# A change to a kernel

A Trainium2 kernel in raw Bass. Each change is traced through the code before it is run; then its result is given, and at the end why.

## The inputs

From the reference program:

~~~python
kernel_name = 'mk_seq_postln_d1_jaxref_r4_6c9aba'
~~~

The reference program's inputs, by name, type and shape:

~~~text
L0_attn_x: float32 [1, 4096, 256]
L0_attn_Wq: float32 [256, 256]
L0_attn_bq: float32 [256]
L0_attn_Wk: float32 [256, 64]
L0_attn_bk: float32 [64]
L0_attn_Wv: float32 [256, 64]
L0_attn_bv: float32 [64]
L0_attn_Wo: float32 [256, 256]
L0_attn_bo: float32 [256]
L0_ffn_W_r: float32 [256, 256]
L0_ffn_W_k: float32 [256, 256]
L0_ffn_W_v: float32 [256, 256]
L0_ffn_mu_r: float32 [256]
L0_ffn_mu_k: float32 [256]
~~~

## The kernel

This version passes the check below. Parts that the changes do not touch are left out, as marked.

~~~python
from contextlib import ExitStack
import concourse.bass as bass
from concourse import mybir
F32 = mybir.dt.float32
BF16 = mybir.dt.bfloat16
ALU = mybir.AluOpType
ACT = mybir.ActivationFunctionType
AX_X = mybir.AxisListType.X
P = 128
HEADS = 16
GROUPS = 4
HPG = HEADS // GROUPS
WINDOW = 128
BLK = 128
SUB = 32
NSUB = BLK // SUB
TILE_KEYS = WINDOW + SUB
SB_BLKS = 4
SB = SB_BLKS * BLK
# ... lines 20 to 28 left out
VCOL = 32
# ... lines 30 to 32 left out
def attention_channel_mix(nc, x_nat, x_feat, w_first, w_rest, out):
    S, D = out.shape[1], out.shape[2]
    DH = D // HEADS
    DKV = GROUPS * DH
    DC = D // P
    NBLK = S // BLK
    NSB = S // SB
    QCH = D // P
# ... lines 41 to 43 left out
    assert 2 * DKV == P and ROWS == 96 and NBLK % SB_BLKS == 0 and NSB % 2 == 0
    N_COLS = NCH + 2 * DC
    MU_COL = NCH
    assert QCH * 2 == HPG and GROUPS * SUB == BLK
    out_blk = out.rearrange("b (t p) d -> (b t) p d", p=BLK)
    q_dram = nc.dram_tensor("q_parts", [2, PARTS, SB_BLKS, QCH, P, BLK], BF16, kind="Internal").ap()
# ... lines 50 to 53 left out
    with ExitStack() as ctx:
        def sb(name, shape, dt=F32):
            return ctx.enter_context(nc.sbuf_tensor(name, shape, dt))
# ... lines 57 to 66 left out
        first = sb("first", [P, N_COLS + DC * NCH * P])
        small_cols = first[:, 0:N_COLS]
        wqkv = first[:, N_COLS:].rearrange("p (c n) -> p c n", c=DC)
        rest_w = sb("rest_w", [P, D + DC * D + 3 * DC * D])
        bo_b = rest_w[:, 0:D]
        wo = rest_w[:, D:D + DC * D].rearrange("p (c n) -> p c n", c=DC)
        w_t = rest_w[:, D + DC * D:].rearrange("p (w c n) -> p w c n", w=3, c=DC)
        minus_half = sb("minus_half", [P, 1])
        warm = sb("warm", [P, 1])
        x_in = sb("x_in", [P, 2, SB_BLKS, D])
        x_bo = sb("x_bo", [P, 2, SB_BLKS, D])
        x_t = sb("x_t", [P, 2, DC, SB])
        kv_proj = sb("kv_proj", [P, SB])
        rest = sb("rest", [P, NCH, SB])
        parts = sb("parts", [P, NCH, PARTS, SB], BF16)
        qs = sb("qs", [P, 2, SB_BLKS, HPG, GROUPS, BLK], BF16)
        ks = sb("ks", [P, 2, GROUPS, WINDOW + SB], BF16)
        vals = sb("vals", [P, 2, SB_BLKS, GROUPS, VCOL])
# ... lines 85 to 88 left out
        probs = sb("probs", [P, 2, NSCORE, HPG * BLK])
        att_t = sb("att_t", [P, HPG * BLK])
        recip = sb("recip", [P, HEADS])
        att = sb("att", [P, D])
        att_c = sb("att_c", [P, DC, BLK])
        y1 = sb("y1", [P, D])
        stats1 = sb("stats1", [P, 6])
        mv1 = sb("mv1", [P, 2])
# ... lines 97 to 104 stand in the diff
        relu_k = sb("relu_k", [P, DC, BLK])
        act_k = sb("act_k", [P, DC, BLK])
        gated = sb("gated", [P, D])
        y2 = sb("y2", [P, D])
        stats2 = sb("stats2", [P, 6])
        mv2 = sb("mv2", [P, 2])
        var2 = sb("var2", [P, 1])
        rstd2 = sb("rstd2", [P, 1])
        shift2 = sb("shift2", [P, 1])
        out_t = sb("out_t", [P, 2, D])
# ... lines 115 to 118 left out
        gen1 = bank("gen1")
# ... lines 120 to 123 left out
        s_zero = sem("s_zero")
# ... lines 125 to 127 left out
        s_xbo = sem("s_xbo")
# ... lines 129 to 155 left out
        s_att_c = sem("s_att_c")
        s_wo_ps = sem("s_wo_ps")
        s_y1 = sem("s_y1")
        s_ln1 = sem("s_ln1")
        s_rstd1 = sem("s_rstd1")
        s_shift1 = sem("s_shift1")
        s_x2 = sem("s_x2")
        s_x2tr = sem("s_x2tr")
        s_x2t = sem("s_x2t")
        s_x2p = sem("s_x2p")
        s_diff = sem("s_diff")
        s_mix = sem("s_mix")
        s_r = sem("s_r")
        s_k = sem("s_k")
        s_tanh = sem("s_tanh")
        s_relu = sem("s_relu")
        s_act_k = sem("s_act_k")
        s_v = sem("s_v")
        s_gated = sem("s_gated")
        s_y2 = sem("s_y2")
        s_ln2 = sem("s_ln2")
        s_rstd2 = sem("s_rstd2")
        s_shift2 = sem("s_shift2")
        s_out = sem("s_out")
        s_store = [sem("s_store0"), sem("s_store1")]
        def later(t, n):
# ... lines 182 to 189 stand in the diff
            if isinstance(t, int) and t == 0:
                return i // 2 + 1
            return t * NSCORE - NSCORE // 2 + i + 1
        def max_bank(t, j, i):
            if j in THREE_BANKS and later(t, 1):
                return (max_ps[0], max_ps[1], proj_ps)[i % 3]
            return max_ps[i % 2]
        block = ctx.enter_context(nc.Block())
        def run(eng, start, step, tail=None):
            def superblock(s, par, left=2):
                for j in range(SB_BLKS):
                    step(s, j, par, project=left > 0, coming=left > 1, maxima=left > 0 or j < SB_BLKS - 1,
                         scores=True)
            start()
            superblock(0, 0)
            for s in range(1, NSB - 3):
# ... lines 206 to 212 stand in the diff
        def behind(t, j, scores, n):
            return later(t, n) and (scores or j - n < SB_BLKS)
        @block.sync
        def _(sp):
            def load_x(s, par):
                if later(s, 2):
                    sp.wait_ge(s_proj, (s - 1) * NCH)
                    sp.nop(nofuse=True)
                sp.dma_start(x_t[:, par], x_feat[s]).then_inc(s_xt[par], 16)
                if later(s, 2):
                    sp.wait_ge(s_xbo, s - 1)
                    sp.nop(nofuse=True)
                sp.dma_start(x_in[:, par], x_nat[s]).then_inc(s_x[par], 16)
            def spill_q(s, par, m):
                sp.wait_ge(s_lo, s * NCH + m + 2)
                sp.nop(nofuse=True)
                for a in range(PARTS):
                    sp.dma_start(q_dram[par, a, :, m].rearrange("j p t -> p j t"),
                                 parts[:, 1 + m, a, :].rearrange("p (j t) -> p j t", t=BLK)).then_inc(s_spill_q, 16)
            def spill_k(s):
                sp.wait_ge(s_lo, s * NCH + 1)
                sp.nop(nofuse=True)
                sp.dma_start(k_dram[:, :, bass.ds(s * SB, SB)].rearrange("a p t -> p a t"),
                             parts[0:DKV, 0]).then_inc(s_spill_k, 16)
            def stack_q(s, par, rep):
                if rep == 0:
                    sp.wait_ge(s_spill_q, s * SPILLS + SPILLS)
                    sp.nop(nofuse=True)
                    if later(s, 2):
                        sp.wait_ge(s_score, scored(s * SB_BLKS - SB_BLKS - 1, NSCORE - 1))
# ... lines 243 to 246 left out
            def stack_k(s, par, rep):
# ... lines 248 to 251 left out
                if not later(s, 1):
                    sp.dma_start(ks[rep * DH:(rep + 1) * DH, par, :, WINDOW:], src[:, :, 0:SB]).then_inc(s_stack, 16)
                else:
                    sp.dma_start(ks[rep * DH:(rep + 1) * DH, par],
                                 src[:, :, bass.ds(s * SB - WINDOW, WINDOW + SB)]).then_inc(s_stack, 16)
# ... lines 257 to 262 left out
            def store(t, buf):
                sp.wait_ge(s_out, t + 1)
                sp.nop(nofuse=True)
                sp.dma_start(out_blk[t], out_t[:, buf]).then_inc(s_store[buf], 16)
# ... lines 267 to 278 left out
            def step(s, j, par, project, coming, maxima, scores):
                t = s * SB_BLKS + j
                if project and j == 2:
# ... lines 282 to 285 left out
                if project and j == 0:
# ... lines 287 to 289 left out
                if project and j == 1:
                    spill_q(s + 1, 1 - par, 1)
                if maxima:
                    max_in(t + 1, *at(j, par, 1))
                if project and j == 0:
                    spill_q(s + 1, 1 - par, 0)
                    for rep in range(3):
                        stack_k(s + 1, 1 - par, rep)
# ... lines 298 to 305 stand in the diff
                    sp.nop(nofuse=True)
            run(sp, start, step, tail)
        @block.gpsimd
        def _(pool):
            def x_plus_bo(s, par):
                if later(s, 2):
                    pool.wait_ge(s_y1, (s - 1) * SB_BLKS)
                pool.wait_ge(s_x[par], loaded(s, par))
                nc.gpsimd.tensor_tensor(x_bo[:, par], x_in[:, par],
                                        bo_b.unsqueeze(1).to_broadcast([P, SB_BLKS, D]), ALU.add).then_inc(s_xbo, 1)
# ... lines 316 to 318 left out
            def mask(t, i, buf):
                pool.wait_ge(s_exp, scored(t, i))
                pool.nop(nofuse=True)
                v = probs[:, buf, i].rearrange("p (h q) -> p h q", q=BLK)
                sign = 1 if i % 2 else -1
                nc.gpsimd.affine_select(out=v, in_=v, compare_op=ALU.is_ge if i % 2 else ALU.is_gt, fill=0.0,
                                        base=0, pattern=[[0, HPG], [sign, BLK]],
                                        channel_multiplier=-sign).then_inc(s_prob, 1)
            def rstd(u, var, mv, out_, shift, ready, done, shifted):
                pool.wait_ge(ready, u * 3 + 3)
                nc.gpsimd.tensor_tensor(out_[:, :], var[:, :], minus_half[:, :], ALU.pow).then_inc(done, 1)
                pool.wait_ge(done, u + 1)
                nc.gpsimd.tensor_scalar(shift[:, :], mv[:, 0:1], out_[:, 0:1], -1.0, ALU.mult,
                                        ALU.mult).then_inc(shifted, 1)
# ... lines 333 to 355 left out
                pool.wait_ge(s_restw, 16)
                x_plus_bo(0, 0)
                for m in range(NCH):
                    low_part(0, m)
                x_plus_bo(1, 1)
                for m in range(NCH):
                    low_part(1, m)
# ... lines 363 to 389 stand in the diff
                if ahead and j == 0:
# ... lines 391 to 401 stand in the diff
                if ahead and j == 0:
                    low_part(s + 1, 2)
            run(pool, start, step)
        @block.scalar
        def _(act):
            def high_part(s, m, ps=None):
                act.wait_ge(s_proj, s * NCH + m + 1)
                if later(s, 1):
                    if m:
                        act.wait_ge(s_spill_q, s * SPILLS)
                    else:
                        act.wait_ge(s_spill_k, s * 16)
                nc.scalar.activation(parts[:, m, 0], (ps or proj_ps)[:, 0:SB], ACT.Identity,
                                     bias=small_cols[:, m:m + 1]).then_inc(s_hi, 1)
                if m == 0:
                    if later(s, 1):
                        act.wait_ge(s_vtr, s)
                    nc.scalar.activation(kv_proj[:, :], (ps or proj_ps)[:, 0:SB], ACT.Identity,
                                         bias=small_cols[:, 0:1]).then_inc(s_pcp, 1)
            def middle_part(s, m):
                act.wait_ge(s_rest, s * NCH + m + 1)
                nc.scalar.copy(parts[:, m, 1], rest[:, m]).then_inc(s_mid, 1)
            def exps(t, i, buf):
                act.wait_ge(s_score, scored(t, i))
                if i <= 1 and later(t, 2):
                    act.wait_ge(s_av, t - 1)
                nc.scalar.activation(probs[:, buf, i], score_ps[i % 2][:, :], ACT.Exp, scale=SCALE).then_inc(s_exp, 1)
            def start():
# ... lines 430 to 433 left out
                for m in range(NCH):
                    high_part(0, m, (proj_ps, max_ps[0], max_ps[1])[m])
                    if m:
                        middle_part(0, m - 1)
                middle_part(0, NCH - 1)
                high_part(1, 0)
                middle_part(1, 0)
                high_part(1, 1)
                middle_part(1, 1)
                high_part(1, 2)
                middle_part(1, 2)
# ... lines 445 to 529 stand in the diff
        @block.vector
        def _(dve):
            def rest_part(s, m, ps=None):
                dve.wait_ge(s_hi, s * NCH + m + 1)
                if m == 0:
                    dve.wait_ge(s_pcp, s + 1)
                if later(s, 1):
                    dve.wait_ge(s_lo, s * NCH - NCH + m + 1)
                nc.vector.scalar_tensor_tensor(out=rest[:, m], in0=(ps or proj_ps)[:, 0:SB],
                                               scalar=small_cols[:, m:m + 1], in1=parts[:, m, 0],
                                               op0=ALU.add, op1=ALU.subtract).then_inc(s_rest, 1)
            def val_copy(s, par):
                dve.wait_ge(s_vtr, s + 1)
                if later(s, 2):
                    dve.wait_ge(s_av, s * SB_BLKS - 3)
                nc.vector.tensor_copy(vals[:, par, :, :, 0:DH],
                                      proj_ps[:, 0:SB].rearrange("p (j x g d) -> p j x g d", x=2, g=GROUPS, d=DH)[:, :, 1]
                                      ).then_inc(s_val, 1)
            def tile_q(t, s, j, par):
                if j == 0:
                    dve.wait_ge(s_stack, s * STACKS + STACKS)
                nc.vector.tensor_copy(q_tiles[:, j % 2].rearrange("r n (h q) -> r n h q", q=SUB),
                                      qs[0:ROWS, par, j].rearrange("r h g (n q) -> r (g n) h q", q=SUB)
                                      ).then_inc(s_tiles, 1)
            def tile_max(t, j, i):
                n = min(TPB, NTILE - TPB * i)
                dve.wait_ge(s_maxsc, t * NMAXB + i + 1)
                nc.vector.tensor_reduce(neg_max[:, TPB * i:TPB * i + n],
                                        max_bank(t, j, i)[:, 0:n * TILE_KEYS].rearrange("p (n k) -> p n k", k=TILE_KEYS),
                                        AX_X, ALU.max, negate=True).then_inc(s_max, 1)
# ... lines 560 to 568 left out
            def moments(u, y, y_done, stats, mv, var, done):
                dve.wait_ge(y_done, u + 1)
                nc.vector.bn_stats(stats[:, :], y[:, :]).then_inc(done, 1)
                dve.wait_ge(done, u * 3 + 1)
                dve.nop(nofuse=True)
                nc.vector.bn_aggr(mv[:, :], stats[:, :]).then_inc(done, 1)
                dve.wait_ge(done, u * 3 + 2)
                nc.vector.tensor_scalar(var[:, :], mv[:, 1:2], EPS, None, ALU.add).then_inc(done, 1)
            def start():
                nc.vector.memset(ks[ROWS:P], 1.0).then_inc(s_zero, 1)
# ... lines 579 to 585 stand in the diff
                nc.vector.tensor_copy(ident_b[:, :], ident[:, :]).then_inc(s_masks, 1)
                for m in range(NCH):
                    rest_part(0, m, (proj_ps, max_ps[0], max_ps[1])[m])
                val_copy(0, 0)
                dve.wait_ge(s_const, 5 + 3 * HPG)
                for n in range(TPB):
                    nc.vector.tensor_copy(edge_mask[:, n], edge_f[:, :, :]).then_inc(s_masks, 1)
# ... lines 593 to 595 left out
                tile_q(0, 0, 0, 0)
                tile_q(1, 0, 1, 0)
                for i in range(NMAXB):
                    tile_max(0, 0, i)
                turn_max(0, 0)
                rest_part(1, 2)
                val_copy(1, 1)
# ... lines 603 to 685 stand in the diff
                    val_copy(s + 1, 1 - par)
                if ahead and j == 0:
                    rest_part(s + 1, 2)
            run(dve, start, step)
        @block.tensor
        def _(pe):
            def project_chunk(s, m, par, ps=None):
                if m == 0:
                    pe.wait_ge(s_xt[par], loaded(s, par))
                    if later(s, 1):
                        pe.wait_ge(s_val, s)
                    if later(s, 2):
                        pe.wait_ge(s_max, (s - 1) * SB_BLKS * NMAXB)
                elif ps is None:
                    pe.wait_ge(s_rest, s * NCH + m)
                    if m == 1:
                        pe.wait_ge(s_pcp, s + 1)
                    if m == 1 and later(s, 2):
                        pe.wait_ge(s_max, ((s - 1) * SB_BLKS + 2) * NMAXB)
                for c in range(DC):
                    ins = nc.tensor.matmul((ps or proj_ps)[:, 0:SB], wqkv[:, c, m * P:(m + 1) * P], x_t[:, par, c],
                                           start=(c == 0), stop=(c == DC - 1))
                ins.then_inc(s_proj, 1)
            def v_turn(s):
                pe.wait_ge(s_pcp, s + 1)
                pe.wait_ge(s_rest, s * NCH + (NCH if later(s, 1) else 1))
                if later(s, 2):
                    pe.wait_ge(s_max, ((s - 1) * SB_BLKS + 3) * NMAXB)
                for b in range(SB_BLKS):
                    ins = nc.tensor.transpose(proj_ps[:, b * BLK:(b + 1) * BLK],
                                              kv_proj[:, b * BLK:(b + 1) * BLK], ident[:, :])
                ins.then_inc(s_vtr, 1)
            def max_scores(t, j, par, i, s=0, project=False):
                if i == 0:
                    pe.wait_ge(s_tiles, t + 1)
                    if later(t, 1):
                        pe.wait_ge(s_max, t * NMAXB - 1)
                elif i == 1:
                    if later(t, 1):
                        pe.wait_ge(s_max, t * NMAXB)
                elif j in THREE_BANKS and later(t, 1):
                    if i == 2:
                        if project and later(s, 1) and j == 1:
                            pe.wait_ge(s_rest, s * NCH + NCH + 1)
                            pe.wait_ge(s_pcp, s + 2)
                        elif project and later(s, 1) and j == 2:
                            pe.wait_ge(s_rest, s * NCH + 2 * NCH)
                        else:
                            pe.wait_ge(s_val, s + 2 if project else s + 1)
                    elif i > 2:
                        pe.wait_ge(s_max, t * NMAXB + i - 2)
                elif i >= 2:
                    pe.wait_ge(s_max, t * NMAXB + i - 1)
                tiles = range(TPB * i, min(TPB * (i + 1), NTILE))
                out_ps = max_bank(t, j, i)[:, 0:len(tiles) * TILE_KEYS]
                if later(t, 1):
                    edges = out_ps.rearrange("p (n e k) -> p n e k", n=len(tiles), k=SUB)[:, :, 0::TILE_KEYS // SUB - 1, :]
                    nc.tensor.matmul(edges, ident_b[:, :], edge_mask[:, 0:len(tiles)], start=True, stop=False,
                                     skip_group_check=True)
                for k, tile in enumerate(tiles):
                    g, n = tile // NSUB, tile % NSUB
                    dst = out_ps[:, k * TILE_KEYS:(k + 1) * TILE_KEYS]
                    if not later(t, 1):
                        nc.tensor.matmul(dst, ident_b[:, :], first_mask[:, n], start=(k == 0), stop=False,
                                         skip_group_check=True)
                    k0 = j * BLK + n * SUB
                    ins = nc.tensor.matmul(dst, q_tiles[:, j % 2, tile],
                                           ks[0:ROWS, par, g, k0:k0 + TILE_KEYS], start=False,
                                           stop=(k == len(tiles) - 1), skip_group_check=True)
                ins.then_inc(s_maxsc, 1)
            def score(t, j, par, i):
                g = i // 2
                if i == 0 or (i == 1 and not later(t, 1)):
                    pe.wait_ge(s_maxin, t * MAX_IN + MAX_IN)
                if later(t, 1):
                    pe.wait_ge(s_exp, scored(t, i) - 2)
                elif i > 1:
                    pe.wait_ge(s_exp, scored(t, i) - 1)
                k0 = j * BLK + (WINDOW if i % 2 else 0)
                nc.tensor.matmul(score_ps[i % 2][:, :].rearrange("p (h q) -> p h q", q=BLK),
                                 ks[0:ROWS + MPARTS, par, g, k0:k0 + BLK], qs[0:ROWS + MPARTS, par, j, :, g, :],
                                 start=True, stop=True).then_inc(s_score, 1)
            def values(t, j, par, half):
                if half == 0:
                    pe.wait_ge(s_prob, scored(t, NSCORE - 1))
                    if later(t, 1):
                        pe.wait_ge(s_att_c, t)
                jk, pk = at(j, par, half - 1)
                if half or later(t, 1):
                    for g in range(GROUPS):
                        ins = nc.tensor.matmul(av_ps[g * VCOL:(g + 1) * VCOL, :], vals[:, pk, jk, g, :],
                                               probs[:, j % 2, 2 * g + half], start=(half == 0 or not later(t, 1)),
                                               stop=(half == 1), skip_group_check=True)
                if half:
                    ins.then_inc(s_av, 1)
            def start():
                pe.wait_ge(s_first, 16)
                for m in range(NCH):
                    project_chunk(0, m, 0, (proj_ps, max_ps[0], max_ps[1])[m])
                pe.wait_ge(s_ident, 1)
                v_turn(0)
                for m in range(QCH):
                    project_chunk(1, m, 1)
                pe.wait_ge(s_zero, 5)
                pe.wait_ge(s_masks, 2 + TPB)
                for i in range(NMAXB):
                    max_scores(0, 0, 0, i)
                    if i == 1:
                        project_chunk(1, QCH, 1)
                v_turn(1)
                pe.wait_ge(s_restw, 16)
# ... lines 797 to 816 stand in the diff
                    pe.wait_ge(s_att_t, t)
                    for h in range(HPG):
                        ins = nc.tensor.transpose(av_ps[:, h * P:(h + 1) * P], att_t[:, h * BLK:(h + 1) * BLK],
                                                  ident[:, :])
                    ins.then_inc(s_atr, 1)
                def turn_attention():
                    pe.wait_ge(s_att, t)
                    for c in range(DC):
# ... lines 825 to 850 stand in the diff
                    ins.then_inc(s_wo_ps, 1)
# ... lines 852 to 904 stand in the diff
def _columns(a, n):
    return a.reshape(n, P).T
def kernel(**inputs):
    import numpy as np
    import concourse.bacc as bacc
    from concourse.bass_utils import run_bass_kernel_spmd
    def given(name):
        return np.asarray(inputs[name])
    x = given("L0_attn_x")
    B, S, D = x.shape
    DH = D // HEADS
    NSB, DC = B * S // SB, D // P
    x_nat = x.reshape(NSB, SB_BLKS, P, D).transpose(0, 2, 1, 3)
    x_feat = x.reshape(NSB, SB, DC, P).transpose(0, 3, 2, 1)
# ... lines 919 to 924 left out
    w_first = np.concatenate([_columns(cols, cols.size // P)]
                             + [wqkv[c * P:(c + 1) * P] for c in range(DC)], axis=1)
    halves = [given("L0_attn_Wo")] + [given(n).T for n in ("L0_ffn_W_r", "L0_ffn_W_k", "L0_ffn_W_v")]
    w_rest = np.concatenate([np.broadcast_to(given("L0_attn_bo"), (P, D))]
                            + [w[c * P:(c + 1) * P] for w in halves for c in range(DC)], axis=1)
# ... lines 930 to 938 left out
~~~

## The check

Each version is built for the chip and then run in the instruction-level simulator with its race detector on. The run must end, and the outputs must be finite and agree with the reference within bounds. A version can fail by a data race, a semaphore race, a deadlock, NaN or inf, wrong values, a read of memory that it has not written, or a refusal by the build. The simulator fills memory that was never written with NaN and refuses most reads of bytes that still belong to an earlier tile.

## Change 1, to the kernel above

~~~diff
--- before.py
+++ after.py
@@ -97,8 +97,8 @@
         var1 = sb("var1", [P, 1])
         rstd1 = sb("rstd1", [P, 1])
         shift1 = sb("shift1", [P, 1])
-        x2 = sb("x2", [P, 2, D])
-        x2_t = sb("x2_t", [P, 2, DC, 1 + BLK])
+        x2 = sb("x2", [P, 3, D])
+        x2_t = sb("x2_t", [P, DC, 1 + SB])
         diff = sb("diff", [P, DC, BLK])
         mix = sb("mix", [P, 2, DC, BLK])
         tanh_r = sb("tanh_r", [P, D])
@@ -182,8 +182,6 @@
             return not isinstance(t, int) or t >= n
         def at(j, par, d):
             return (j + d) % SB_BLKS, par ^ ((j + d) // SB_BLKS & 1)
-        def stored(s, j):
-            return s * (16 * SB_BLKS // 2) + 16 * ((j - 5) // 2 + 1) + 1
         def loaded(s, par):
             return s * 8 + 16 - 8 * par
         def scored(t, i):
@@ -206,7 +204,7 @@
                 superblock(s, s % 2)
             for left in (2, 1, 0):
                 superblock(NSB - 1 - left, (NSB - 1 - left) % 2, left)
-            for j in range(SB_BLKS, SB_BLKS + 3):
+            for j in range(SB_BLKS, SB_BLKS + 4):
                 step(NSB - 1, j, 1, project=False, coming=False, maxima=False, scores=False)
             if tail:
                 tail()
@@ -298,8 +296,8 @@
                 if project and j == 1:
                     for rep in range(3):
                         stack_q(s + 1, 1 - par, rep)
-                if behind(t, j, scores, 3):
-                    store(t - 3, (j - 3) % 2)
+                if behind(t, j, scores, 4):
+                    store(t - 4, j % 2)
             def tail():
                 for buf in range(2):
                     sp.wait_ge(s_store[buf], 16 * (NBLK // 2) + 1)
@@ -363,27 +361,29 @@
             def step(s, j, par, project, coming, maxima, scores):
                 t = s * SB_BLKS + j
                 ahead = project and later(s, 1)
-                f2, f3 = (behind(t, j, scores, n) for n in (2, 3))
-                u2 = (j - 2) % 2
-                def difference():
-                    pool.wait_ge(s_x2t, t - 1)
-                    if later(t, 3):
-                        pool.wait_ge(s_x2p, t - 2)
-                    nc.gpsimd.tensor_tensor(diff[:, :, :], x2_t[:, u2, :, 1:], x2_t[:, u2, :, 0:BLK],
+                f2, f3, f4 = (behind(t, j, scores, n) for n in (2, 3, 4))
+                def difference(u):
+                    pool.wait_ge(s_x2t, u + 1)
+                    if u:
+                        pool.wait_ge(s_mix, u * 4)
+                    if u and u % SB_BLKS == 0:
+                        pool.wait_ge(s_x2p, u // SB_BLKS)
+                    k0 = u % SB_BLKS * BLK
+                    nc.gpsimd.tensor_tensor(diff[:, :, :], x2_t[:, :, k0 + 1:k0 + 1 + BLK], x2_t[:, :, k0:k0 + BLK],
                                             ALU.subtract).then_inc(s_diff, 1)
-                if scores and later(t, 1):
+                if f3:
+                    difference(t - 3)
+                if scores and t:
                     mask(t, 0, j % 2)
+                if scores:
+                    mask(t, 1, j % 2)
+                if scores and t:
+                    mask(t, 2, j % 2)
                 if f2:
                     rstd(t - 2, var1, mv1, rstd1, shift1, s_ln1, s_rstd1, s_shift1)
                 if scores:
-                    mask(t, 1, j % 2)
-                if scores and later(t, 1):
-                    mask(t, 2, j % 2)
-                if f2:
-                    difference()
-                if scores:
                     mask(t, 3, j % 2)
-                if scores and later(t, 1):
+                if scores and t:
                     mask(t, 4, j % 2)
                 if coming and j == 3:
                     low_part(s + 2, 0)
@@ -391,11 +391,11 @@
                     low_part(s + 1, 1)
                 if scores:
                     mask(t, 5, j % 2)
-                if f3:
-                    rstd(t - 3, var2, mv2, rstd2, shift2, s_ln2, s_rstd2, s_shift2)
+                if f4:
+                    rstd(t - 4, var2, mv2, rstd2, shift2, s_ln2, s_rstd2, s_shift2)
                 if ahead and j == 2:
                     x_plus_bo(s + 1, 1 - par)
-                if scores and later(t, 1):
+                if scores and t:
                     mask(t, 6, j % 2)
                 if scores:
                     mask(t, 7, j % 2)
@@ -445,85 +445,85 @@
             def step(s, j, par, project, coming, maxima, scores):
                 t = s * SB_BLKS + j
                 ahead = project and later(s, 1)
-                f1, f2, f3 = (behind(t, j, scores, n) for n in (1, 2, 3))
-                u2, u3 = (j - 2) % 2, (j - 3) % 2
-                def first_norm():
-                    act.wait_ge(s_shift1, t - 1)
-                    if later(t, 4):
-                        act.wait_ge(s_x2tr, t - 3)
-                        act.wait_ge(s_y2, t - 3)
-                    nc.scalar.activation(x2[:, u2], y1[:, :], ACT.Identity, bias=shift1[:, 0:1],
-                                         scale=rstd1[:, 0:1]).then_inc(s_x2, 1)
-                def second_norm():
-                    act.wait_ge(s_shift2, t - 2)
-                    if later(t, 5):
-                        act.wait_ge(s_store[u3], stored(s, j))
-                    nc.scalar.activation(out_t[:, u3], y2[:, :], ACT.Identity, bias=shift2[:, 0:1],
-                                         scale=rstd2[:, 0:1]).then_inc(s_out, 1)
+                f1, f2, f3, f4 = (behind(t, j, scores, n) for n in (1, 2, 3, 4))
                 def att_t_copy():
                     act.wait_ge(s_av, t)
                     nc.scalar.copy(att_t[:, :], av_ps[:, :]).then_inc(s_att_t, 1)
-                def x2_t_copy():
-                    act.wait_ge(s_x2tr, t - 1)
-                    if later(t, 4):
-                        act.wait_ge(s_mix, (t - 3) * 4)
-                    nc.scalar.copy(x2_t[:, (j - 2) % 2, :, 1:],
-                                   gen1[:, 0:DC * BLK].rearrange("p (c q) -> p c q", q=BLK)).then_inc(s_x2t, 1)
                 def att_c_copy():
                     act.wait_ge(s_ctr, t)
                     nc.scalar.copy(att_c[:, :, :],
                                    av_ps[:, 0:D].rearrange("p (c q) -> p c q", q=BLK)).then_inc(s_att_c, 1)
-                def tanh():
-                    act.wait_ge(s_r, t - 1)
+                def first_norm(u):
+                    act.wait_ge(s_shift1, u + 1)
+                    if u >= 3:
+                        act.wait_ge(s_x2tr, u - 2)
+                        act.wait_ge(s_y2, u - 2)
+                    nc.scalar.activation(x2[:, u % 3], y1[:, :], ACT.Identity, bias=shift1[:, 0:1],
+                                         scale=rstd1[:, 0:1]).then_inc(s_x2, 1)
+                def x2_t_copy(u):
+                    act.wait_ge(s_x2tr, u + 1)
+                    if u >= SB_BLKS:
+                        act.wait_ge(s_mix, (u - 2) * 4)
+                    k0 = 1 + u % SB_BLKS * BLK
+                    nc.scalar.copy(x2_t[:, :, k0:k0 + BLK],
+                                   gen1[:, 0:DC * BLK].rearrange("p (c q) -> p c q", q=BLK)).then_inc(s_x2t, 1)
+                def tanh(u):
+                    act.wait_ge(s_r, u + 1)
                     nc.scalar.activation(tanh_r[:, :], gen0[:, 0:D], ACT.Tanh, scale=0.5).then_inc(s_tanh, 1)
-                def relu():
-                    act.wait_ge(s_k, t - 1)
+                def relu(u):
+                    act.wait_ge(s_k, u + 1)
                     nc.scalar.activation(relu_k[:, :, :], gen0[:, 0:DC * BLK].rearrange("p (c q) -> p c q", q=BLK),
                                          ACT.Relu).then_inc(s_relu, 1)
-                def square():
-                    act.wait_ge(s_relu, t - 1)
+                def square(u):
+                    act.wait_ge(s_relu, u + 1)
                     nc.scalar.activation(act_k[:, :, :], relu_k[:, :, :], ACT.Square).then_inc(s_act_k, 1)
-                if scores and later(t, 1):
+                def second_norm(u):
+                    act.wait_ge(s_shift2, u + 1)
+                    if u >= 2:
+                        act.wait_ge(s_store[u % 2], 16 * (u // 2) + 1)
+                    nc.scalar.activation(out_t[:, u % 2], y2[:, :], ACT.Identity, bias=shift2[:, 0:1],
+                                         scale=rstd2[:, 0:1]).then_inc(s_out, 1)
+                if scores and t:
                     exps(t, 0, j % 2)
                 if scores:
                     exps(t, 1, j % 2)
-                if f2:
-                    first_norm()
-                if scores and later(t, 1):
-                    exps(t, 2, j % 2)
-                if f2:
-                    x2_t_copy()
                 if f1:
                     att_t_copy()
+                if scores and t:
+                    exps(t, 2, j % 2)
                 if scores:
                     exps(t, 3, j % 2)
+                if f3:
+                    tanh(t - 3)
+                if ahead and j == 0:
+                    high_part(s + 1, 1)
                 if coming and j == 3:
                     high_part(s + 2, 0)
-                if ahead and j == 0:
-                    high_part(s + 1, 1)
-                if scores and later(t, 1):
+                if f2:
+                    first_norm(t - 2)
+                if scores and t:
                     exps(t, 4, j % 2)
-                if f2:
-                    tanh()
+                if scores:
+                    exps(t, 5, j % 2)
+                if f3:
+                    relu(t - 3)
+                    square(t - 3)
                 if ahead and j == 0:
                     middle_part(s + 1, 1)
-                if scores:
-                    exps(t, 5, j % 2)
+                if scores and t:
+                    exps(t, 6, j % 2)
                 if f1:
                     att_c_copy()
                 if ahead and j == 0:
                     high_part(s + 1, 2)
                 if coming and j == 3:
                     middle_part(s + 2, 0)
-                if scores and later(t, 1):
-                    exps(t, 6, j % 2)
-                if f3:
-                    second_norm()
                 if f2:
-                    relu()
-                    square()
+                    x2_t_copy(t - 2)
                 if scores:
                     exps(t, 7, j % 2)
+                if f4:
+                    second_norm(t - 4)
                 if ahead and j == 0:
                     middle_part(s + 1, 2)
             run(act, start, step)
@@ -579,7 +579,7 @@
                 nc.vector.memset(ks[0:ROWS, 0, :, 0:WINDOW], 0.0).then_inc(s_zero, 1)
                 nc.vector.memset(vals[:, :, :, :, DH:DH + 1], 1.0).then_inc(s_zero, 1)
                 nc.vector.memset(vals[:, :, :, :, DH + 1:], 0.0).then_inc(s_zero, 1)
-                nc.vector.memset(x2_t[:, 0, :, 0:1], 0.0).then_inc(s_zero, 1)
+                nc.vector.memset(x2_t[:, :, 0:1], 0.0).then_inc(s_zero, 1)
                 for buf in range(2):
                     nc.vector.memset(out_t[:, buf, 0:1], 0.0).then_inc(s_store[buf], 1)
                 dve.wait_ge(s_ident, 1)
@@ -603,83 +603,87 @@
             def step(s, j, par, project, coming, maxima, scores):
                 t = s * SB_BLKS + j
                 ahead = project and later(s, 1)
-                f1, f2, f3 = (behind(t, j, scores, n) for n in (1, 2, 3))
-                jw, pw = at(j, par, -2)
-                u2, u3 = (j - 2) % 2, (j - 3) % 2
-                def mixed(w):
-                    dve.wait_ge(s_diff, t - 1)
-                    if later(t, 3):
-                        dve.wait_ge(s_k if w else s_r, t - 2)
+                f1, f2, f3, f4 = (behind(t, j, scores, n) for n in (1, 2, 3, 4))
+                jn = (j + 1) % SB_BLKS
+                def token_before(u):
+                    if u and u % SB_BLKS == 0:
+                        dve.wait_ge(s_x2t, u)
+                        nc.vector.tensor_copy(x2_t[:, :, 0:1], x2_t[:, :, SB:SB + 1]).then_inc(s_x2p, 1)
+                def mixed(u, w):
+                    dve.wait_ge(s_diff, u + 1)
+                    if u:
+                        dve.wait_ge(s_k if w else s_r, u)
+                    k0 = u % SB_BLKS * BLK
                     for c in range(DC):
                         nc.vector.scalar_tensor_tensor(
                             out=mix[:, w, c], in0=diff[:, c],
                             scalar=small_cols[:, MU_COL + w * DC + c:MU_COL + w * DC + c + 1],
-                            in1=x2_t[:, u2, c, 0:BLK], op0=ALU.mult, op1=ALU.add).then_inc(s_mix, 1)
-                def token_before():
-                    if later(t, 3):
-                        dve.wait_ge(s_x2t, t - 2)
-                        nc.vector.tensor_copy(x2_t[:, u2, :, 0:1],
-                                              x2_t[:, 1 - u2, :, BLK:BLK + 1]).then_inc(s_x2p, 1)
-                def gate():
-                    dve.wait_ge(s_v, t - 2)
-                    dve.wait_ge(s_tanh, t - 2)
+                            in1=x2_t[:, c, k0:k0 + BLK], op0=ALU.mult, op1=ALU.add).then_inc(s_mix, 1)
+                def gate(u):
+                    dve.wait_ge(s_v, u + 1)
+                    dve.wait_ge(s_tanh, u + 1)
                     nc.vector.scalar_tensor_tensor(out=gated[:, :], in0=tanh_r[:, :], scalar=1.0,
                                                    in1=gen0[:, 0:D], op0=ALU.add, op1=ALU.mult).then_inc(s_gated, 1)
-                def second_residual():
-                    dve.wait_ge(s_gated, t - 2)
-                    dve.wait_ge(s_x2, t - 2)
-                    if later(t, 4):
-                        dve.wait_ge(s_out, t - 3)
+                def second_residual(u):
+                    dve.wait_ge(s_gated, u + 1)
+                    dve.wait_ge(s_x2, u + 1)
+                    if u:
+                        dve.wait_ge(s_out, u)
                     nc.vector.scalar_tensor_tensor(out=y2[:, :], in0=gated[:, :], scalar=0.5,
-                                                   in1=x2[:, u3], op0=ALU.mult, op1=ALU.add).then_inc(s_y2, 1)
-                    moments(t - 3, y2, s_y2, stats2, mv2, var2, s_ln2)
+                                                   in1=x2[:, u % 3], op0=ALU.mult, op1=ALU.add).then_inc(s_y2, 1)
+                    moments(u, y2, s_y2, stats2, mv2, var2, s_ln2)
                 def normalise():
                     dve.wait_ge(s_atr, t)
                     acc = av_ps[:, :].rearrange("p (h g v) -> p h g v", h=HPG, v=VCOL)
                     rc = recip[:, :].rearrange("p (h g v) -> p h g v", h=HPG, v=1)
                     nc.vector.reciprocal(rc, acc[:, :, :, DH:DH + 1]).then_inc(s_recip, 1)
                     dve.wait_ge(s_recip, t)
-                    if later(t, 2):
+                    if t >= 2:
                         dve.wait_ge(s_ctr, t - 1)
                     nc.vector.tensor_tensor(att[:, :].rearrange("p (g h v) -> p h g v", g=GROUPS, v=DH),
                                             acc[:, :, :, 0:DH], rc.to_broadcast([P, HPG, GROUPS, DH]),
                                             ALU.mult).then_inc(s_att, 1)
                 def tiles_ahead():
-                    jn, pn = at(j, par, 2)
-                    tile_q(t + 2, s if j < SB_BLKS - 2 else s + 1, jn, pn)
-                def first_residual():
-                    dve.wait_ge(s_wo_ps, t - 1)
-                    dve.wait_ge(s_xbo, s + 1 if j >= 2 else s)
-                    if later(t, 3):
-                        dve.wait_ge(s_x2, t - 2)
-                    nc.vector.tensor_tensor(y1[:, :], gen1[:, 0:D], x_bo[:, pw, jw], ALU.add).then_inc(s_y1, 1)
-                    moments(t - 2, y1, s_y1, stats1, mv1, var1, s_ln1)
-                if maxima:
-                    tile_max(t + 1, (j + 1) % SB_BLKS, 0)
+                    jt, pt = at(j, par, 2)
+                    tile_q(t + 2, s if j < SB_BLKS - 2 else s + 1, jt, pt)
+                def first_residual(u):
+                    dve.wait_ge(s_wo_ps, u + 1)
+                    dve.wait_ge(s_xbo, u // SB_BLKS + 1)
+                    if u:
+                        dve.wait_ge(s_x2, u)
+                    nc.vector.tensor_tensor(y1[:, :], gen1[:, 0:D], x_bo[:, u // SB_BLKS % 2, u % SB_BLKS],
+                                            ALU.add).then_inc(s_y1, 1)
+                    moments(u, y1, s_y1, stats1, mv1, var1, s_ln1)
+                if maxima:
+                    tile_max(t + 1, jn, 0)
+                if f3:
+                    token_before(t - 3)
+                if maxima:
+                    tile_max(t + 1, jn, 1)
+                if f4:
+                    gate(t - 4)
+                if maxima:
+                    tile_max(t + 1, jn, 2)
+                if f3:
+                    mixed(t - 3, 0)
+                if maxima:
+                    tile_max(t + 1, jn, 3)
+                if f3:
+                    mixed(t - 3, 1)
                 if f2:
-                    first_residual()
-                    token_before()
-                if maxima:
-                    tile_max(t + 1, (j + 1) % SB_BLKS, 1)
-                    tile_max(t + 1, (j + 1) % SB_BLKS, 2)
-                if f3:
-                    gate()
-                if maxima:
-                    tile_max(t + 1, (j + 1) % SB_BLKS, 3)
-                    tile_max(t + 1, (j + 1) % SB_BLKS, 4)
-                    tile_max(t + 1, (j + 1) % SB_BLKS, 5)
+                    first_residual(t - 2)
+                if maxima:
+                    tile_max(t + 1, jn, 4)
+                    tile_max(t + 1, jn, 5)
                     turn_max(t + 1, j + 1)
                 if coming and j == 3:
                     rest_part(s + 2, 0)
                 if ahead and j == 0:
                     rest_part(s + 1, 1)
+                if f4:
+                    second_residual(t - 4)
                 if f1:
                     normalise()
-                if f2:
-                    mixed(0)
-                    mixed(1)
-                if f3:
-                    second_residual()
                 if maxima and (project or j < SB_BLKS - 2):
                     tiles_ahead()
                 if ahead and j == 1:
@@ -797,20 +801,19 @@
             def step(s, j, par, project, coming, maxima, scores):
                 t = s * SB_BLKS + j
                 ahead = project and later(s, 1)
-                f1, f2, f3 = (behind(t, j, scores, n) for n in (1, 2, 3))
+                f1, f2, f3, f4 = (behind(t, j, scores, n) for n in (1, 2, 3, 4))
                 jn, pn = at(j, par, 1)
                 jv, pv = at(j, par, -1)
-                u2 = (j - 2) % 2
-                def second_product():
-                    pe.wait_ge(s_act_k, t - 2)
+                def second_product(u):
+                    pe.wait_ge(s_act_k, u + 1)
                     for c in range(DC):
                         ins = nc.tensor.matmul(gen0[:, 0:D], act_k[:, c], w_t[:, 2, c], start=(c == 0),
                                                stop=(c == DC - 1))
                     ins.then_inc(s_v, 1)
-                def turn_x2():
-                    pe.wait_ge(s_x2, t - 1)
+                def turn_x2(u):
+                    pe.wait_ge(s_x2, u + 1)
                     for c in range(DC):
-                        ins = nc.tensor.transpose(gen1[:, c * BLK:(c + 1) * BLK], x2[:, u2, c * P:(c + 1) * P],
+                        ins = nc.tensor.transpose(gen1[:, c * BLK:(c + 1) * BLK], x2[:, u % 3, c * P:(c + 1) * P],
                                                   ident[:, :])
                     ins.then_inc(s_x2tr, 1)
                 def turn_back():
@@ -825,26 +828,26 @@
                         ins = nc.tensor.transpose(av_ps[:, c * BLK:(c + 1) * BLK], att[:, c * P:(c + 1) * P],
                                                   ident[:, :])
                     ins.then_inc(s_ctr, 1)
-                def r_product():
-                    pe.wait_ge(s_mix, (t - 2) * 4 + 2)
-                    if f3:
-                        pe.wait_ge(s_gated, t - 2)
+                def r_product(u):
+                    pe.wait_ge(s_mix, u * 4 + 2)
+                    if u:
+                        pe.wait_ge(s_gated, u)
                     for c in range(DC):
                         ins = nc.tensor.matmul(gen0[:, 0:D], mix[:, 0, c], w_t[:, 0, c], start=(c == 0),
                                                stop=(c == DC - 1))
                     ins.then_inc(s_r, 1)
-                def k_product():
-                    pe.wait_ge(s_mix, (t - 2) * 4 + 4)
-                    pe.wait_ge(s_tanh, t - 1)
+                def k_product(u):
+                    pe.wait_ge(s_mix, u * 4 + 4)
+                    pe.wait_ge(s_tanh, u + 1)
                     for o in range(DC):
                         for c in range(DC):
                             ins = nc.tensor.matmul(gen0[:, o * BLK:(o + 1) * BLK], w_t[:, 1, c, o * P:(o + 1) * P],
                                                    mix[:, 1, c], start=(c == 0), stop=(c == DC - 1))
                     ins.then_inc(s_k, 1)
-                def output_product():
-                    pe.wait_ge(s_att_c, t - 1)
-                    if f3:
-                        pe.wait_ge(s_x2t, t - 2)
+                def output_product(u):
+                    pe.wait_ge(s_att_c, u + 1)
+                    if u:
+                        pe.wait_ge(s_x2t, u)
                     for c in range(DC):
                         ins = nc.tensor.matmul(gen1[:, 0:D], att_c[:, c], wo[:, c], start=(c == 0),
                                                stop=(c == DC - 1))
@@ -852,53 +855,54 @@
                 if maxima:
                     max_scores(t + 1, jn, pn, 0, s, project)
                     max_scores(t + 1, jn, pn, 1, s, project)
+                if f4:
+                    second_product(t - 4)
+                if maxima:
+                    max_scores(t + 1, jn, pn, 2, s, project)
+                if scores and t:
+                    score(t, j, par, 0)
                 if f2:
-                    output_product()
-                if maxima:
-                    max_scores(t + 1, jn, pn, 2, s, project)
-                if f3:
-                    second_product()
-                if scores and later(t, 1):
-                    score(t, j, par, 0)
+                    output_product(t - 2)
+                if scores:
+                    score(t, j, par, 1)
                 if maxima:
                     max_scores(t + 1, jn, pn, 3, s, project)
-                if scores:
-                    score(t, j, par, 1)
-                if maxima:
-                    max_scores(t + 1, jn, pn, 4, s, project)
-                    max_scores(t + 1, jn, pn, 5, s, project)
                 if f1:
                     values(t - 1, jv, pv, 0)
-                if f2:
-                    turn_x2()
-                if scores and later(t, 1):
+                if scores and t:
                     score(t, j, par, 2)
                 if f1:
                     values(t - 1, jv, pv, 1)
+                if maxima:
+                    max_scores(t + 1, jn, pn, 4, s, project)
                 if scores:
                     score(t, j, par, 3)
+                if maxima:
+                    max_scores(t + 1, jn, pn, 5, s, project)
+                if f3:
+                    r_product(t - 3)
+                if ahead and j == 0:
+                    project_chunk(s + 1, 1, 1 - par)
                 if coming and j == 3:
                     project_chunk(s + 2, 0, par)
-                if ahead and j == 0:
-                    project_chunk(s + 1, 1, 1 - par)
                 if ahead and j == 1:
                     v_turn(s + 1)
+                if scores and t:
+                    score(t, j, par, 4)
                 if f1:
                     turn_back()
-                if scores and later(t, 1):
-                    score(t, j, par, 4)
-                if f2:
-                    r_product()
                 if scores:
                     score(t, j, par, 5)
+                if f3:
+                    k_product(t - 3)
+                if scores and t:
+                    score(t, j, par, 6)
                 if f1:
                     turn_attention()
+                if f2:
+                    turn_x2(t - 2)
                 if ahead and j == 0:
                     project_chunk(s + 1, 2, 1 - par)
-                if scores and later(t, 1):
-                    score(t, j, par, 6)
-                if f2:
-                    k_product()
                 if scores:
                     score(t, j, par, 7)
             run(pe, start, step)
~~~

### Trace

**Step 1. The hunks, in order.**
- Buffers: `x2` goes from 2 to 3 slots. `x2_t` goes from two 129-column halves to one `[P, DC, 1 + SB]` strip.
- `stored` is removed.
- The drain runs `j` = 4..7 instead of 4..6.
- Sync: `store(t - 4, j % 2)` under `behind(.., 4)`.
- Pool: `difference(u)` runs for u = t-3 at the head of the step, `rstd` on `s_ln2` for t-4, masks reordered around them.
- Scalar: `first_norm` and `x2_t_copy` for t-2, `tanh`, `relu` and `square` for t-3, `second_norm` for t-4, all moved.
- Vector: the start memset covers `x2_t[:, :, 0:1]`. `token_before` and `mixed` serve t-3, `gate` and `second_residual` t-4, `first_residual` t-2.
- Tensor: `second_product` for t-4, `r_product` and `k_product` for t-3, `output_product` and `turn_x2` for t-2. Banks gen0, gen1, av_ps.

**Step 2. Sizes and counts.** 2·DKV = 128 gives DH = 16, D = 256, DC = 2, NCH = 3. `x2` grows by 1024 bytes per partition and `x2_t` from 2064 to 4104. The growth is about 3 KiB. The total cannot be formed from the printed lines, but the large printed tensors (qs and probs 32 KiB each, the rest 10 KiB or less) sit far below the roughly 208 KiB that the Trainium skill gives as usable. `mixed` adds 2 to `s_mix` per call, so 4 per block; the waits `u * 4 + 2` and `u * 4 + 4` match.

**Step 3. Loop ends.** `for s in range(1, NSB - 3)` gives Python integers, so `u % 3`, `if u` and `scores and t` are build-time tests. In the drain at j = 4, f1 to f4 hold; at 5, f2 to f4; at 6, f3 and f4; at 7, f4 alone. Each stage runs exactly NBLK times. `store(t - 4, j % 2)` picks slot u % 2 because t - 4 and j have equal parity.

**Step 4. `out_t`.** `second_norm(u)` waits `s_store[u % 2]` for `16 * (u // 2) + 1`. For u = 2 that is 17: the memset's 1 and store 0's 16. For u = 7 it is 49, stores 1, 3 and 5. The removed `stored` gave the same count for its block.

**Step 5. Could `x2_t_copy(u)` overwrite columns still being read?** For u = 4 it writes columns 1..128. Readers of those are `difference(0)`, `mixed(0, ·)`, and, for column 128, `difference(1)` and `mixed(1, ·)`. The wait is `s_mix >= (4 - 2) * 4 = 8`, so blocks 0 and 1 are fully mixed, and `mixed` itself waited on `s_diff`. For u = 7 it writes columns 385..512, and column 512 is read by `token_before(4)`. The wait is 20, so `mixed(4)` is done; it waited `s_diff >= 5`, and `difference(4)` waited `s_x2p >= 1`, which that copy raises. Ordered. Blocks 0..3 write fresh columns.

**Step 6. Column 0.** For u = 0 it is the memset, one of five increments on `s_zero` that Tensor awaits at start, ahead of every transpose feeding `x2_t`. For u = 4, `token_before` waits `s_x2t >= 4`, so column 512 is written. The old readers of column 0, `difference(0)` and `mixed(0)`, finished before `gate(0)` at t = 4, through s_v back to `k_product(0)` with `s_mix >= 4`; the copy comes at t = 7. For u = 8, `x2_t_copy(7)` already required 20. Vector's own read of the copied column in `mixed(4)` is covered by `s_diff`, which follows `s_x2p`.

**Step 7. `diff`, `mix`, `x2`.** `difference(u)` waits `s_mix >= 4u`, so `mixed(u-1, 1)` is over. `mixed(u, w)` waits `s_r` or `s_k` for u, so the product of u-1 has read `mix[:, w]`. `first_norm(3)` reuses slot 0 and waits `s_x2tr >= 1` and `s_y2 >= 1`: `turn_x2(0)` and `second_residual(0)`, the latter run at t = 4, one step before `first_norm(3)` at t = 5.

**Step 8. `y1`, `y2` and the statistics.** `first_residual(u)` waits `s_x2 >= u`, which follows `s_shift1`, so mv1, var1 and rstd1 of u-1 are free. `second_residual(u)` waits `s_out >= u`, likewise. `x_bo[:, u // 4 % 2, u % 4]` with `s_xbo >= u // 4 + 1` names the right half; its rewrite waits for `s_y1`.

**Step 9. PSUM gen0 and gen1.** gen0: `r_product(u)` waits `s_gated >= u`, `k_product(u)` waits `s_tanh >= u + 1`, `second_product(u)` waits `s_act_k >= u + 1`, whose square follows the relu read. gen1: `turn_x2(u)` follows `first_norm(u)`, hence `first_residual(u)`'s read; `output_product(u)` waits `s_x2t >= u`. act_k: `square(u)` follows `k_product(u)`, issued after `second_product(u-1)`, and the Trainium skill states that matmuls complete in program order. tanh_r: `tanh(u)` follows `r_product(u)`, which follows `gate(u-1)`. No bank has two engines at once.

**Step 10. av_ps and att_c.** `output_product(t - 2)` reads att_c at step t, and the next `att_c_copy` waits `s_ctr >= t`, raised by `turn_attention` later in the same Tensor queue. `values` waits `s_att_c`. The same step's `turn_back` needs `att_t_copy`, now ahead of exps 2; that waits only on `values(t-1, 1)`, which needs score 2 and so exps 0, already issued.

**Step 11. Can the reordered queues wait in a circle?** Middle step t:
- Pool opens with `difference(t-3)`: `x2_t_copy(t-3)` and `mixed(t-4, 1)` belong to step t-1; `token_before(t-3)` follows only `tile_max` 0.
- Vector's `gate(t-4)` needs `second_product(t-4)`, right after max scores 0 and 1. `first_residual(t-2)` needs `output_product(t-2)`, behind score 0 and max scores 2, both satisfiable from `tile_max` 0 or step t-1.
- Max scores 5 needs at most `tile_max` 3, behind `mixed(t-3, 0)`. Then `r_product(t-3)`, `tanh`, and `k_product` follow; score 6 needs exps 4, behind `first_norm(t-2)`, which needs Pool's `rstd` after mask 2. That is met by exps 2 and `first_residual`.
- `turn_attention` needs `normalise`, behind `second_residual(t-4)`, whose `s_out >= t-4` was met in step t-1.

No edge returns.

**Step 12. Projection steps.** At j = 0, `project_chunk(s+1, 1)` needs all six maxima of t+1; `tile_max` 5 depends on nothing after it. `rest_part(s+1, 1)` needs `high_part`, behind tanh, satisfied by `r_product`. `project_chunk(s+1, 2)` needs that `rest_part`, ahead of `second_residual`. At j = 3, Pool's `low_part(s+2, 0)`, if it waits for `middle_part` (its body is left out), needs `att_c_copy`, which needs no later Pool work. At j = 1, `values(t-1, 1)` precedes `v_turn`, so `val_copy`'s s_av is met. THREE_BANKS is left out; its users keep their order against the projections.

**Step 13. Sync.** `store(t-4)` waits for `second_norm(t-4)` at the end of Scalar's step t, which needs `rstd` after mask 5. Nothing in step t needs Sync work placed after it, since max_in and stack_q precede it.

**Step 14. Weighing.** No fault emerged. The riskiest new access is `x2_t_copy` wrapping onto the shared strip; `act.wait_ge(s_mix, (u - 2) * 4)` closes it, with `s_x2p` covering column SB. The remaining doubt is in the left-out lines. The forecast is a pass.

Verdict before the run: it passes the check (chance of passing: 88 in 100).

### Result

The version passed the check.

## Why change 1 passed

A near version deadlocked:

~~~text
DeadlockException: Deadlock detected!
simulate(): machine quiescent with 39 timeline(s) still parked — deadlock:
  core 0 I-146: parked on SemWait { wait: SyncWait { sync_type: semaphore, id: 126, ant_name: Some("s_maxrow"), wait_mode: sem_ge_imm, wait_value: Some(5), wait_reg: None }, receive_overhead_ns: 0 }
  core 0 I-1942: parked on SemWait { wait: SyncWait { sync_type: semaphore, id: 142, ant_name: Some("s_shift1"), wait_mode: sem_ge_imm, wait_value: Some(1), wait_reg: None }, receive_overhead_ns: 8 }
[cut]
~~~

From that version to this one:

~~~diff
--- before.py
+++ after.py
@@ -490,6 +490,4 @@
                 if f1:
                     att_t_copy()
-                if f2:
-                    first_norm(t - 2)
                 if scores and t:
                     exps(t, 2, j % 2)
@@ -502,8 +500,8 @@
                 if coming and j == 3:
                     high_part(s + 2, 0)
+                if f2:
+                    first_norm(t - 2)
                 if scores and t:
                     exps(t, 4, j % 2)
-                if f2:
-                    x2_t_copy(t - 2)
                 if scores:
                     exps(t, 5, j % 2)
@@ -521,4 +519,6 @@
                 if coming and j == 3:
                     middle_part(s + 2, 0)
+                if f2:
+                    x2_t_copy(t - 2)
                 if scores:
                     exps(t, 7, j % 2)
@@ -892,6 +892,4 @@
                 if f1:
                     turn_back()
-                if f2:
-                    turn_x2(t - 2)
                 if scores:
                     score(t, j, par, 5)
@@ -902,4 +900,6 @@
                 if f1:
                     turn_attention()
+                if f2:
+                    turn_x2(t - 2)
                 if ahead and j == 0:
                     project_chunk(s + 1, 2, 1 - par)
~~~

The place most exposed to a hang is `first_norm(t - 2)` in the Scalar queue. It waits `s_shift1 >= u + 1`, which Pool raises in `rstd(t - 2, var1, ...)`. This change moves that `rstd` behind `mask(t, 2, j % 2)`, and that mask waits on `s_exp` for `exps(t, 2, j % 2)`.

In the near version `first_norm(t - 2)` stood just ahead of `exps(t, 2, j % 2)`. Exps 2 could not issue past the wait, mask 2 waited for exps 2, `rstd` stood behind mask 2, and `first_norm` waited for `rstd`. The first trip is t = 2, u = 0, so the wait is 1. The message shows `s_shift1` parked at 1, and `first_norm` holds the only printed wait on it. The `s_maxrow` park is likely a consequence; its lines are left out.

Here `first_norm` follows exps 2 and 3, so mask 2 can finish. The other input, `first_residual(t - 2)`, needs nothing from that `first_norm`. The kernel before the change also had `first_norm` ahead of exps 2, but its `rstd` stood directly after mask 0 and, of that step's exps, needed only exps 0.

The deciding rule, that a queue cannot pass a blocked wait, comes from the code and the message, and agrees with the skill pages' strict FIFO for the Scalar and Pool queues.

The trace in hindsight. The forecast was right. Step 11 decided it: `first_norm(t-2)` "needs Pool's rstd after mask 2", which is "met by exps 2 and first_residual". That is the edge the near version broke. Recounted: the strip's 4104 bytes, store waits 17 and 49, mix waits 8 and 20, and the drain flags all hold. Step 12 rested on left-out lines for `low_part` and THREE_BANKS. Step 2 could not form the full space total. The pass settles the doubt of Step 12 for the simulator only; nothing was run on a chip.

To carry over. When a producer such as `rstd` is moved behind a later mask on one queue, check that its consumer on the other queue stands after the `exps` that this mask waits for.
